# A change to a kernel

A Trainium2 kernel in raw Bass. Each change is traced through the code before it is run; then its result is given, and at the end why.

## The inputs

From the reference program:

~~~python
kernel_name = 'mk_xattn_ffn_d2_seqx_r4_6f47c1'
~~~

The reference program's inputs, by name, type and shape:

~~~text
x: float32 [16, 256, 512]
ctx_2048: float32 [16, 256, 512]
L0_xattn_Wi: float32 [1536, 16]
L0_xattn_bi: float32 [16]
L0_xattn_Wf: float32 [1536, 16]
L0_xattn_bf: float32 [16]
L0_xattn_ln_scale: float32 [512]
L0_ffn_gate_weight: float32 [32, 512]
L0_ffn_gate_up_proj: float32 [32, 384, 512]
L0_ffn_down_proj: float32 [32, 512, 192]
L0_ffn_merge_groups: int32 [32]
L0_ffn_dominant_experts: int32 [8]
L1_xattn_ssm_kernel: float32 [32, 512]
L1_xattn_D: float32 [32]
L1_ffn_gate_w: float32 [512, 7]
L1_ffn_expert_bias: float32 [7]
L1_ffn_shared_w1: float32 [1, 512, 512]
L1_ffn_shared_w2: float32 [1, 256, 512]
L1_ffn_routed_w1: float32 [7, 512, 512]
L1_ffn_routed_w2: float32 [7, 256, 512]
~~~

## The kernel

This version passes the check below. Parts that the changes do not touch are left out, as marked.

~~~python
import itertools
from contextlib import ExitStack
import concourse.bass as bass
from concourse import mybir
F32 = mybir.dt.float32
BF16 = mybir.dt.bfloat16
I32 = mybir.dt.int32
U32 = mybir.dt.uint32
F32R = mybir.dt.float32r
ALU = mybir.AluOpType
ACT = mybir.ActivationFunctionType
AX = mybir.AxisListType.X
P = 128
BANK = 512
class Producer:
    def __init__(self, sem, by):
        self.sem, self.by, self.count = sem, by, 0
    def mark(self, ins):
        ins.then_inc(self.sem, self.by)
        self.count += self.by
        return (self, self.count)
class Engine(Producer):
    def __init__(self, queue, sem):
        super().__init__(sem, 1)
        self.q, self.seen = queue, {}
    def wait(self, *marks):
        for source, count in marks:
            if self.seen.get(id(source), 0) < count:
                self.q.wait_ge(source.sem, count)
                self.seen[id(source)] = count
    def then(self, ins):
        m = self.mark(ins)
        self.wait(m)
        return m
class Bank:
    def __init__(self, tensor):
        self.t, self.read = tensor, ()
def run_together(*parts):
    live = [[g, n, 0] for g, n in parts]
    while live:
        live.sort(key=lambda r: r[2] / r[1])
        r = live[0]
        try:
            next(r[0])
            r[2] += 1
        except StopIteration:
            live.remove(r)
def build_program(nc, io, shapes, phases="ABCD"):
    B, S, D = shapes["x"]
    T = B * S
    KT = D // P
    NH = shapes["bi"][0]
    DH = D // NH
    NE, NG = shapes["gate_weight"][0], shapes["dominant"][0]
    FI = shapes["down_t"][1]
    JT = NG * FI // P
    CH, L = shapes["ssm"]
    HR = S // CH
    ER = shapes["gate_w"][1]
    FF = shapes["shared_w2"][0]
    CAP = max(1, int(1.0 * T / ER))
    TOKT = T // P
    ST = S // P
    BLK = 4
    NB = BLK * P
    EPS_LN, EPS_X = 1e-5, 1e-6
    ones_col = DH
    VW = DH + 1
    main = ExitStack()
    with main:
        def semaphore(name):
            return main.enter_context(nc.semaphore(name))
        pe = Engine(nc.tensor, semaphore("pe_progress"))
        dve = Engine(nc.vector, semaphore("dve_progress"))
        act = Engine(nc.scalar, semaphore("act_progress"))
        pool = Engine(nc.gpsimd, semaphore("pool_progress"))
        sp = Engine(nc.sync, semaphore("sp_progress"))
        engines = (pe, dve, act, pool, sp)
        lanes = {}
        def lane(name):
            if name not in lanes:
                lanes[name] = Producer(semaphore("dma_" + name), 16)
            return lanes[name]
        def load(name, out, in_, queue=sp, ins=None):
            return lane(name).mark(queue.q.dma_start(out, in_) if ins is None else ins)
        banks = [Bank(main.enter_context(nc.psum_tensor(f"bank{i}", [P, BANK], F32)))
                 for i in range(8)]
        def claim(bank):
            pe.wait(*bank.read)
            return bank.t
        def meet():
            marks = [(e, e.count) for e in engines if e.count] + [(l, l.count) for l in lanes.values()]
            for e in engines:
                e.wait(*marks)
        x2_d = nc.dram_tensor("x2_scratch", [T, D], F32)
        q3_d = nc.dram_tensor("xn3_t_scratch", [D, T], F32)
        xn2_d = nc.dram_tensor("xn2_scratch", [T, D], F32)
        x3_d = nc.dram_tensor("x3_scratch", [T, D], F32)
        slots_d = nc.dram_tensor("slots_scratch", [ER * (-(-CAP // 8) * 8), D + 8], F32)
        kpad_d = nc.dram_tensor("ssm_padded_scratch", [CH, P - 1 + L + 1], F32)
        def sbuf(ctx, name, shape, dt=F32):
            return ctx.enter_context(nc.sbuf_tensor(name, shape, dt))
        ident = sbuf(main, "ident", [P, P])
        ident_b = sbuf(main, "ident_b", [P, P], BF16)
        minus_half = sbuf(main, "minus_half", [P, 2 * NH])
        m_c = dve.then(dve.q.memset(ident[:, :], 0.0))
        m_c = dve.mark(dve.q.memset(minus_half[:, :], -0.5))
        pool.wait(m_c)
        consts = pool.then(pool.q.affine_select(out=ident[:, :], in_=ident[:, :], compare_op=ALU.not_equal,
                                                fill=1.0, base=0, pattern=[[-1, P]], channel_multiplier=1))
        pe.wait(consts)
        bn = sbuf(main, "bn", [P, BLK, 6])
        mv = sbuf(main, "mv", [P, BLK, 2])
        rstd = sbuf(main, "rstd", [P, BLK])
        def layernorm(src, dst, n, ready, dst_free=()):
            dve.wait(*ready)
            for i in range(n):
                dve.then(dve.q.bn_stats(bn[:, i, :], src[:, i, :]))
            for i in range(n):
                dve.then(dve.q.bn_aggr(mv[:, i, :], bn[:, i, :]))
            m = dve.then(dve.q.tensor_scalar(rstd[:, 0:n], mv[:, 0:n, 1], EPS_LN, None, ALU.add))
            pool.wait(m)
            m = pool.mark(pool.q.tensor_tensor(rstd[:, 0:n], rstd[:, 0:n], minus_half[:, 0:n], ALU.pow))
            dve.wait(m, *dst_free)
            for i in range(n):
                m = dve.mark(dve.q.tensor_scalar(dst[:, i, :], src[:, i, :], mv[:, i, 0:1],
                                                 rstd[:, i:i + 1], ALU.subtract, ALU.mult))
            dve.wait(m)
            return m
        def to_features(src_tile, dst, bank, evac, ready, dst_free=()):
            t = claim(bank)
            pe.wait(*ready)
            for k in range(KT):
                ins = pe.q.transpose(t[:, k * P:(k + 1) * P], src_tile[:, k * P:(k + 1) * P], ident[:, :])
            m = pe.mark(ins)
            evac.wait(m, *dst_free)
            v = t[:, :].rearrange("p (k n) -> p k n", k=KT)
            ins = (evac.q.tensor_copy(dst, v) if evac is dve else evac.q.copy(dst, v))
            m = evac.mark(ins)
            bank.read = (m,)
            return m
        def split(src, parts, ready, free=()):
            act.wait(*ready, *free)
            m = act.mark(act.q.copy(parts[0], src))
            dve.wait(m, *ready)
            return dve.mark(dve.q.tensor_tensor(parts[1], src, parts[0].bitcast(F32), ALU.subtract))
        def product(out, lhs, rhs, first, last):
            pe.q.matmul(out, lhs[0], rhs[0], start=first, stop=False)
            pe.q.matmul(out, lhs[0], rhs[1], start=False, stop=False)
            return pe.q.matmul(out, lhs[1], rhs[0], start=False, stop=last)
        GH = NG // 2
        JH = GH * FI // P
        NV = NH * VW
        both = ExitStack()
        with both:
            def sb(name, shape, dt=F32, ctx=both):
                return sbuf(ctx, name, shape, dt)
            dom = sb("dom", [1, NG], I32)
            w_gate = [sb(f"w_gate_{c}", [P, KT, GH * FI], F32R) for c in "hl"]
            w_up = [sb(f"w_up_{c}", [P, KT, GH * FI], F32R) for c in "hl"]
            w_down = [sb(f"w_down_{c}", [P, JH, D], F32R) for c in "hl"]
            of_group = sb("of_group", [3 * NE, NG, FI], BF16)
            sel = sb("sel", [3 * NE, T], BF16)
            xn_t = [sb(f"xn_t_{c}", [P, KT, S], F32R) for c in "hl"]
            xn2 = sb("xn2", [P, ST, D])
            th = [sb(f"th{i}", [P, S]) for i in range(2)]
            a_t = [sb(f"a_t_{c}", [P, JH, S], F32R) for c in "hl"]
# ... lines 168 to 171 left out
            xn2v = xn2_d[:, :].rearrange("(b t p) d -> b p t d", p=P, t=ST)
            def half_weights(half, stage):
                sp.wait(got_dom)
                for gl in range(GH):
                    g = half * GH + gl
                    e = sp.q.value_load(dom[0:1, g:g + 1], min_val=0, max_val=NE - 1)
                    expert_of[gl] = e
                    sp.wait(*free["stage"])
                    v = stage.rearrange("p (k n) -> p k n", k=KT)
                    got = load("stage", v, gu[bass.ds(e, 1)].rearrange("a p k n -> (a p) k n"))
# ... lines 182 to 188 left out
                for j0 in range(0, JH, per):
                    sp.wait(*free["stage"])
                    for row in range(j0 * P, (j0 + per) * P):
                        if row % P == 0 or row % FI == 0:
# ... lines 193 to 202 left out
            def merged_ffn(b, half, ready):
                ogr = of_group[:, :, :].rearrange("e g i -> e (g i)")
                for jl in range(JH):
                    J = half * JH + jl
                    cols = slice(jl * P, (jl + 1) * P)
                    b_gu = (b_gu0, b_gu1)[jl % 2]
                    t4, t5 = claim(b_gu)[:, 0:S], b_gu.t[:, S:2 * S]
                    pe.wait(weights_ready[half], *ready)
                    for t, w in ((t4, w_gate), (t5, w_up)):
                        for k in range(KT):
# ... lines 213 to 241 left out
            with one:
                def sb1(name, shape, dt=F32):
                    return sbuf(one, name, shape, dt)
                GW = 32 + NH
# ... lines 246 to 294 left out
                def load_batch(b):
                    if b >= B:
                        return
                    if b >= 3:
                        sp.wait(*stored[b - 3])
                    got["x", b] = load(f"x{b % 3}", x_t[b % 3][:, :, :], xr[b])
                    sp.wait(*free["c_raw"])
                    got["c", b] = load("c", c_raw[:, :, :], ctr[:, :, b * S:(b + 1) * S])
                    sp.wait(*free["v_raw"])
                    got["v", b] = load("v", v_raw[:, :, :], vr[b])
                load_batch(0)
                load("wif", wif_raw[:, :, :, :], io["w_if"].rearrange("(c k p) n -> p c k n", p=P, c=3))
                load("wif", b_if[0:NH, :], io["bi"].rearrange("(n a) -> n a", a=1))
                load("wif", b_if[32:32 + NH, :], io["bf"].rearrange("(n a) -> n a", a=1))
                got_wif = load("wif", ln_s[:, :], io["ln_scale"].rearrange("(a n) -> a n", a=1).broadcast_to([P, D]))
                got_dom = load("dom", dom[:, :], io["dominant"].rearrange("(a n) -> a n", a=1))
                load("router", wr_raw[:, :, :], io["gate_weight_t"].rearrange("(k p) n -> p k n", p=P))
                for c in range(3):
                    got_router = load("router", merge_i[c * NE:(c + 1) * NE, :], io["merge"].rearrange("(n a) -> n a", a=1))
                dve.q.memset(zero[:, :], 0.0)
                dve.q.memset(m3[:, :], 0.0)
# ... lines 316 to 320 left out
                pool.wait(m)
                pool.q.affine_select(out=ident_b[:, :], in_=ident_b[:, :], compare_op=ALU.not_equal, fill=1.0, base=0,
                                     pattern=[[-1, P]], channel_multiplier=1)
                for c in range(3):
                    pool.then(pool.q.affine_select(out=head_of[:, :], in_=head_of[:, :], compare_op=ALU.not_equal,
                                                   fill=1.0, base=-32 * c, pattern=[[-1, NH]], channel_multiplier=1))
                m = pool.mark(pool.q.iota(of_group[:, :, :], pattern=[[1, NG], [0, FI]], base=0,
                                          channel_multiplier=0, allow_small_or_imprecise_dtypes=True))
                pe.wait(m)
                act.wait(m)
                dve.wait(got_router, m)
                dve.then(dve.q.tensor_copy(merge_f[:, :], merge_i[:, :]))
                group_ready = dve.mark(dve.q.tensor_scalar(of_group[:, :, :], of_group[:, :, :], merge_f[:, 0:1], None,
                                                           ALU.is_equal))
                pe.wait(group_ready)
                router_ready = split(wr_raw[:, :, :], [p[:, :, :] for p in w_router], (got_router,))
                dve.wait(got_wif)
                m = dve.then(dve.q.tensor_tensor(wif_raw[:, 1, :, :], wif_raw[:, 1, :, :], wif_raw[:, 2, :, :], ALU.add))
                act.wait(m)
                for c in range(2):
                    for lo in (0, NH):
                        at_ = 32 if lo else 0
                        gates_w = split(wif_raw[:, c, :, lo:lo + NH], [p[:, c, :, at_:at_ + NH] for p in w_if], (m,))
                free["e"][1] = (gates_w, router_ready)
                x1_ready = {}
                def per_head(a):
                    return a[:, :, :].unsqueeze(3).broadcast_to([P, ST, NH, DH])
                g_tok = [sb1(f"g_tok{i}", [P, ST, NH]) for i in range(2)]
                en_tok = [sb1(f"en_tok{i}", [P, ST, NH]) for i in range(2)]
                at_ready = {}
                def operands(b):
                    x = x_t[b % 3]
                    ln = layernorm(x, xn, ST, (got["x", b],), free["xn"])
                    act.wait(got["c", b], *free["c_t"])
                    m = act.mark(act.q.copy(c_t[0][:, :, :], c_raw[:, :, :]))
                    pool.wait(m, got["c", b])
                    c_ready = pool.mark(pool.q.tensor_tensor(c_t[1][:, :, :], c_raw[:, :, :], c_t[0][:, :, :].bitcast(F32),
                                                             ALU.subtract))
                    free["c_raw"] = (c_ready,)
                    yield
                    for t in range(ST):
                        bank = (b_qk0, b_qk1)[t % 2]
                        tb = claim(bank)
                        pe.wait(ln)
                        for k in range(KT):
                            ins = pe.q.transpose(tb[:, k * P:(k + 1) * P], xn[:, t, k * P:(k + 1) * P], ident[:, :])
                        m = pe.mark(ins)
                        q_ready = split(tb[:, :].rearrange("p (k n) -> p k n", k=KT),
                                        [p[:, :, t * P:(t + 1) * P] for p in q_t], (m,), free["q_t"])
                        bank.read = (q_ready,)
                        yield
                    free["xn"] = (m,)
                    tb = claim(b_m)
                    pe.wait(gates_w, q_ready, c_ready)
                    for k in range(2 * KT):
                        src = q_t if k < KT else c_t
                        ins = product(tb[0:GW, 0:S], [p[:, k // KT, k % KT, :] for p in w_if],
                                      [p[:, k % KT, :] for p in src], k == 0, k == 2 * KT - 1)
                    m = pe.mark(ins)
                    dve.wait(m)
                    dve.q.tensor_scalar(fg[:, :], tb[32:32 + NH, 0:S], b_if[32:32 + NH, 0:1], None, ALU.add)
                    m = dve.then(dve.q.tensor_scalar(ig[:, :], tb[0:NH, 0:S], b_if[0:NH, 0:1], None, ALU.add))
                    b_m.read = (m,)
                    m = dve.mark(dve.q.scalar_tensor_tensor(la[:, :], fg[:, :], -1.0, fg[:, :], ALU.mult, ALU.max))
                    act.wait(m)
                    act.then(act.q.activation(la[:, :], la[:, :], ACT.Exp, scale=-1.0))
                    m = act.mark(act.q.activation(la[:, :], la[:, :], ACT.Ln, bias=1.0))
                    yield
                    dve.wait(m, *free["gm"])
                    dve.then(dve.q.scalar_tensor_tensor(la[:, :], fg[:, :], 0.0, la[:, :], ALU.min, ALU.subtract))
                    dve.then(dve.q.tensor_tensor_scan(fg[:, :], la[:, :], zero[:, :], 0.0, ALU.add, ALU.add))
                    dve.then(dve.q.tensor_tensor(gm[0:NH, :], ig[:, :], fg[:, :], ALU.subtract))
# ... lines 393 to 416 left out
                def values(b):
                    act.wait(got["v", b], *free["v3"])
                    m = act.mark(act.q.copy(v3[0][:, :, :], v_raw[:, :, :]))
                    pool.wait(m, got["v", b])
                    m = pool.then(pool.q.tensor_tensor(v_raw[:, :, :], v_raw[:, :, :], v3[0][:, :, :], ALU.subtract))
                    act.wait(m)
                    m = act.mark(act.q.copy(v3[1][:, :, :], v_raw[:, :, :]))
                    pool.wait(m)
                    v_ready = pool.mark(pool.q.tensor_tensor(v3[2][:, :, :], v_raw[:, :, :], v3[1][:, :, :], ALU.subtract))
                    free["v_raw"] = (v_ready,)
                    at_ready[b]["v"] = v_ready
                    load_batch(b + 1)
                QUADS = NH // 4
                done = {}
                def blocks_of(quad):
                    return e_t[quad % 3][:, :].rearrange("p (i a c) -> p i a c", i=4, a=3)
# ... lines 433 to 474 left out
                def high(b, quad):
                    e = e_t[quad % 3]
                    act.wait(done["scores", b, quad], *free["c3"])
                    m = act.mark(act.q.copy(c3[0][:, :], e[:, :]))
                    pool.wait(m, done["scores", b, quad])
                    done["rest", b, quad] = pool.mark(pool.q.tensor_tensor(e[:, :], e[:, :], c3[0][:, :], ALU.subtract))
                def middle(b, quad):
                    act.wait(done["rest", b, quad])
                    done["middle", b, quad] = act.mark(act.q.copy(c3[1][:, :], e_t[quad % 3][:, :]))
                def low(b, quad):
                    dve.wait(done["middle", b, quad])
                    m = dve.mark(dve.q.tensor_tensor(c3[2][:, :], e_t[quad % 3][:, :], c3[1][:, :], ALU.subtract))
                    free["e"][quad % 3] = (m,)
                    done["parts", b, quad] = m
                def weighted_values(b, quad):
# ... lines 490 to 501 left out
                    free["c3"] = free["v3"] = (m,)
                    act.wait(m, *free["h_t"])
                    m = act.mark(act.q.copy(h_t[:, :, quad * 4:quad * 4 + 4, :], hv))
                    b_h.read = done["h", b] = (m,)
# ... lines 506 to 524 left out
                def attention(b):
                    yield from operands(b)
                    values(b)
                    for s in range(QUADS + 1):
                        yield from stages(b, s)
# ... lines 530 to 566 left out
                def first_half(b):
                    x = x_t[b % 3]
                    ln = layernorm(x, xn2, ST, (x1_ready[b],), free["xn2"])
                    sp.wait(ln)
                    xn_saved = load("xn2s", xn2v[b], xn2[:, :, :])
                    for i in range(ST):
# ... lines 573 to 636 left out
                    for done in merged_ffn(b, 0, (xt, m)):
# ... lines 638 to 643 left out
                        yield
                    sp.wait(m)
                    stored[b] = (load(f"x2s{b % 3}", x2v[b], x[:, :, :]),)
                    yield
                def weights_first():
                    weights_ready[0] = yield from half_weights(0, stage)
                free["tok"] = [(), ()]
                def rest_of(b):
                    yield from attention_end(b)
                    yield from first_half(b)
# ... lines 654 to 666 left out
            with two:
                def sb2(name, shape, dt=F32):
                    return sbuf(two, name, shape, dt)
# ... lines 670 to 681 left out
                def fetch(b):
                    if b >= B:
                        return
                    sp.wait(*xl_free[b % 2])
                    got2["n", b] = load(f"xl{b % 2}", xl[b % 2][:, :, :], xn2v[b])
                    sp.wait(*xp_free[b % 3])
                    got2["x", b] = load(f"xp{b % 3}", xp[b % 3][:, :, :], x2v[b])
                def turn(b):
                    for i in range(ST):
                        bank = (b_qk1, b_m)[i % 2]
                        t = claim(bank)
                        pe.wait(got2["n", b])
                        for k in range(KT):
                            ins = pe.q.transpose(t[:, k * P:(k + 1) * P], xl[b % 2][:, i, k * P:(k + 1) * P], ident[:, :])
                        m = pe.mark(ins)
                        xt2[b] = split(t[:, :].rearrange("p (k n) -> p k n", k=KT),
                                       [p[:, :, i * P:(i + 1) * P] for p in xn_t2[b % 2]], (m,), t2_free[b % 2])
                        bank.read = (xt2[b],)
                    xl_free[b % 2] = (m,)
                def finish(b, ready):
                    nonlocal xn3_free
                    xb = xp[b % 3]
                    sp.wait(ready)
                    st = load(f"x2f{b % 3}", x2v[b], xb[:, :, :])
                    xp_free[b % 3] = (st,)
                    ln = layernorm(xb, xn3, ST, (ready,), xn3_free)
                    act.wait(*t3_free[b % 2])
                    for i in range(ST):
                        m = to_features(xn3[:, i, :], xn3_t[b % 2][:, :, i * P:(i + 1) * P], (b_qk0, b_h)[i % 2], act, (ln,))
                    xn3_free = (m,)
                    sp.wait(m)
                    t3_free[b % 2] = (load(f"q3_{b % 2}", q3_d[:, b * S:(b + 1) * S].rearrange("(k p) n -> p k n", p=P),
                                           xn3_t[b % 2][:, :, :]),)
                fetch(0)
                fetch(1)
                turn(0)
                before = None
                for b in range(B):
                    xn_t = xn_t2[b % 2]
                    n = i = 0
                    for done in merged_ffn(b, 1, (xt2[b],)):
                        n += 1
                        if n == 1 and b + 1 < B:
                            turn(b + 1)
                        if n == 3 and before:
                            finish(*before)
                        if n == 4:
                            fetch(b + 2)
                        if done:
                            bank, mm = done
                            dve.wait(mm, got2["x", b])
                            m = dve.mark(dve.q.tensor_tensor(xp[b % 3][:, i, :], xp[b % 3][:, i, :], bank.t[:, :], ALU.add))
                            bank.read = (m,)
                            i += 1
                    t2_free[b % 2] = free["xn_t"]
                    before = (b, m)
                finish(*before)
        meet()
        cc = ExitStack()
        HB = B // 2
        HT = HB * S
        NP_ = HR * (HR // 2) + HR // 2
        with cc:
            def sb(name, shape, dt=F32):
                return sbuf(cc, name, shape, dt)
            ssm = sb("ssm", [CH, P + L])
            dskip = sb("dskip", [CH, 1])
            cr = sb("cr", [P, KT, HT])
            qo = sb("qo", [P, KT, HT])
            toep = [sb(f"toep{i}", [P, L]) for i in range(3)]
            kx = sb("kx", [P, KT, HB, 12])
            kv = [sb(f"kv{i}", [P, KT, HB, NP_]) for i in range(2)]
            qx = sb("qx", [P, KT, HB, 16])
            yf = sb("yf", [P, KT, HB, HR, HR])
            x3 = [sb(f"x3_{i}", [P, D]) for i in range(2)]
            x2l = [sb(f"x2l{i}", [P, D]) for i in range(2)]
            m = dve.mark(dve.q.memset(ssm[:, :], 0.0))
            sp.wait(m)
            load("ssm", ssm[:, P - 1:P - 1 + L], io["ssm"][:, :])
            m = load("ssm", dskip[:, :], io["skip"].rearrange("(n a) -> n a", a=1))
            dve.wait(m)
            m = dve.then(dve.q.tensor_scalar(ssm[:, P - 1:P], ssm[:, P - 1:P], dskip[:, 0:1], None, ALU.add))
            sp.wait(m)
            kpad = load("ssm", kpad_d[:, :], ssm[:, :])
            sp.wait(kpad)
            ct = io["ctx_rev"].rearrange("(k p) n -> p k n", p=P)
            qd = q3_d[:, :].rearrange("(k p) n -> p k n", p=P)
            toep_read = [(), (), ()]
            kx_free = qx_free = yf_free = ()
            kv_free = [(), ()]
            conv_banks, tr_banks = banks[0:4], banks[4:6]
            x3_free = [(), ()]
            x2l_free = [(), ()]
            out_stored = ()
            for half in range(2):
                cols = slice(half * HT, (half + 1) * HT)
                sp.wait(*kx_free, *qx_free)
                for k in range(KT):
                    got_cr = load("cr", cr[:, k, :], ct[:, k, cols])
                sp.wait(*out_stored)
                for k in range(KT):
                    got_q = load("qo", qo[:, k, :], qd[:, k, cols])
                cv = cr[:, :, :].rearrange("p k (b h i) -> p k b h i", b=HB, i=HR)
                qv = qo[:, :, :].rearrange("p k (b h i) -> p k b h i", b=HB, i=HR)
                for h in range(CH):
                    n = half * CH + h
                    sp.wait(*toep_read[n % 3])
                    row = kpad_d[h:h + 1, :]
                    src = bass.AP(row.tensor, row.offset, [[1, P], [1, L]])
                    got_t = load(f"toep{n % 3}", toep[n % 3][:, :], src)
                    kvn = kv[n % 2]
                    pool.wait(got_cr, *kx_free)
                    pool.q.tensor_copy(kx[:, :, :, 0:8], cv[:, :, :, h, :])
                    pool.then(pool.q.tensor_copy(kx[:, :, :, 8:12], cv[:, :, :, h, 0:4]))
                    pool.wait(*kv_free[n % 2])
                    for d in range(5):
                        w = HR if d < 4 else HR // 2
                        m_kv = pool.mark(pool.q.tensor_tensor(kvn[:, :, :, d * HR:d * HR + w], kx[:, :, :, 0:w],
                                                              kx[:, :, :, d:d + w], ALU.mult))
                    pool.wait(m_kv)
                    kx_free = (m_kv,)
                    dve.wait(got_q, *qx_free)
                    dve.q.tensor_copy(qx[:, :, :, 0:8], qv[:, :, :, h, :])
                    m_qx = dve.mark(dve.q.tensor_copy(qx[:, :, :, 8:15], qv[:, :, :, h, 0:7]))
                    pe.wait(got_t, m_kv)
                    for o in range(KT):
                        t = claim(conv_banks[o])
                        for k in range(o + 1):
                            ins = pe.q.matmul(t[:, 0:HB * NP_], toep[n % 3][:, (o - k) * P:(o - k + 1) * P],
                                              kvn[:, k, :, :].rearrange("p b c -> p (b c)"),
                                              start=(k == 0), stop=(k == o))
                        m_y = pe.mark(ins)
                        y = t[:, 0:HB * NP_].rearrange("p (b c) -> p b c", b=HB)
                        act.wait(m_y, *yf_free)
                        f = yf[:, o]
                        act.q.copy(f[:, :, 0:4, :].rearrange("p b d j -> p b (d j)"), y[:, :, 0:32])
                        for w in range(2):
                            act.q.copy(f[:, :, 4, 4 * w:4 * w + 4], y[:, :, 32:36])
                        for d in range(5, 8):
                            c = 8 - d
                            act.q.copy(f[:, :, d, 0:c], y[:, :, c * 8 + d:c * 8 + 8])
                            m_f = act.mark(act.q.copy(f[:, :, d, c:8], y[:, :, c * 8:c * 8 + 8 - c]))
                        conv_banks[o].read = (m_f,)
                        dve.wait(m_f, m_qx)
                        base = qx[:, o, :, :]
                        win = bass.AP(base.tensor, base.offset, [list(base.ap[0]), [16, HB], [1, 8], [1, 8]])
                        dve.then(dve.q.tensor_tensor(f, f, win, ALU.mult))
                        m_o = dve.then(dve.q.tensor_reduce(qv[:, o, :, h, :], f.rearrange("p b d j -> p b j d"), AX, ALU.add))
                    toep_read[n % 3] = (m_y,)
                    kv_free[n % 2] = (m_y,)
                    yf_free = (m_o,)
                    qx_free = (m_o,)
                for i in range(HT // P):
                    g = half * (HT // P) + i
                    s = i % 2
                    sp.wait(*x2l_free[s])
                    got = load(f"x2l{s}", x2l[s][:, :], x2_d[g * P:(g + 1) * P, :])
                    t = claim(tr_banks[s])
                    pe.wait(m_o)
                    for k in range(KT):
                        ins = pe.q.transpose(t[:, k * P:(k + 1) * P], qo[:, k, i * P:(i + 1) * P], ident[:, :])
                    m = pe.mark(ins)
                    dve.wait(m, got, *x3_free[s])
                    m = dve.mark(dve.q.tensor_tensor(x3[s][:, :], x2l[s][:, :], t[:, :], ALU.add))
                    tr_banks[s].read = x2l_free[s] = (m,)
                    sp.wait(m)
                    st = load(f"x3s{s}", x3_d[g * P:(g + 1) * P, :], x3[s][:, :])
                    x3_free[s] = (st,)
                out_stored = ((pe, pe.count),)
        meet()
        dd = ExitStack()
        with dd:
            def sb(name, shape, dt=F32, ctx=dd):
                return sbuf(ctx, name, shape, dt)
            FT = FF // P
            SPAD = -(-CAP // 8) * 8
            HALF = SPAD // 2
            N7 = ER * TOKT
            NBLK = T // NB
            w1_raw = sb("w1_raw", [P, KT, 2 * FF])
            w2_raw = sb("w2_raw", [P, FT, D])
            w1s = [[sb(f"w1_{i}_{c}", [P, KT, 2 * FF], F32R) for c in "hl"] for i in range(2)]
            w2s = [[sb(f"w2_{i}_{c}", [P, FT, D], F32R) for c in "hl"] for i in range(1)] * 2
            xt = [sb(f"xt_{c}", [P, KT, NB], F32R) for c in "hl"]
            sg = [sb(f"sg{i}", [P, NB]) for i in range(2)]
            pr = sb("pr", [P, NB])
            at = [sb(f"at_{c}", [P, FT, NB], F32R) for c in "hl"]
            gw = [sb(f"gw_{c}", [P, KT, ER], F32R) for c in "hl"]
            raw_free, w_free, xt_free, at_free = (), [(), ()], (), ()
            w2_free = ()
            pr_free = ()
            sg_free = [(), ()]
            w_order = [(io["shared_w1"], io["shared_w2"])] + [(io["routed_w1"][e], io["routed_w2"][e]) for e in range(ER)]
            split_done = {}
            def expert_weights(n):
                nonlocal raw_free
                s = n % 2
                a, c = w_order[n]
                sp.wait(*raw_free)
                load("wraw", w1_raw[:, :, :], a.rearrange("(k p) n -> p k n", p=P))
                got = load("wraw", w2_raw[:, :, :], c.rearrange("(k p) n -> p k n", p=P))
                for k in range(KT):
                    m = split(w1_raw[:, k, :], [w[:, k, :] for w in w1s[s]], (got,), w_free[s])
                    yield
                for f in range(FT):
                    m = split(w2_raw[:, f, :], [w[:, f, :] for w in w2s[s]], (got,), w2_free)
                    yield
                split_done[n] = m
                raw_free = (m,)
            def ffn_hidden(n, c0, w, ready):
                nonlocal pr_free
                s = n % 2
                pe.wait(split_done[n], *ready)
# ... lines 895 to 914 left out
            with tok:
# ... lines 916 to 921 left out
                before = sb("before", [P, ER, ER], ctx=tok)
# ... lines 923 to 938 left out
                base = sb("base", [P, ER], ctx=tok)
# ... lines 940 to 953 left out
                BIG = 1 << 20
# ... lines 955 to 961 left out
                act.wait(consts)
                sp.wait(consts)
                for s0 in range(0, ER * SPAD, P):
                    n = min(P, ER * SPAD - s0)
# ... lines 966 to 972 left out
                def transposed(i, j, ready):
                    bank = banks[4 + i % 2]
                    t = claim(bank)
                    pe.wait(*ready)
                    for k in range(KT):
                        ins = pe.q.transpose(t[:, k * P:(k + 1) * P], rows[:, i, k * P:(k + 1) * P], ident[:, :])
                    m = pe.mark(ins)
                    v = t[:, :].rearrange("p (k n) -> p k n", k=KT)
                    m = split(v, [p[:, :, j * P:(j + 1) * P] for p in xt], (m,), xt_free)
                    bank.read = (m,)
                    return m
# ... lines 984 to 987 left out
                for blk in range(NBLK):
                    for j in range(BLK):
                        i = blk * BLK + j
                        sp.wait(*x3_free[i % 3])
                        gx = load(f"x3l{i % 3}", x3i[i % 3][:, :], x3_d[i * P:(i + 1) * P, :])
                        ln = layernorm(x3i[i % 3][:, :].unsqueeze(1), rows[:, i:i + 1, 0:D], 1, (gx,))
# ... lines 994 to 1010 left out
                def route():
# ... lines 1012 to 1040 left out
                    def per_expert(a):
                        return a[:, :].unsqueeze(2).broadcast_to([P, ER, TOKT])
                    def flat(a):
                        return a[:, :, :].rearrange("p e t -> p (e t)")
                    def count(limit, op, into):
                        dve.then(dve.q.tensor_tensor(into[:, :, :], score[:, :, :], per_expert(limit), op))
                        m = dve.then(dve.q.tensor_reduce(cnt[:, :], into[:, :, :], AX, ALU.add))
                        t = claim(b_lg)
                        pe.wait(m)
                        m = pe.mark(pe.q.matmul(t[:, 0:ER], ones[:, :], cnt[:, :], start=True, stop=True))
                        return t, m
# ... lines 1052 to 1108 left out
                def shared():
                    nonlocal xt_free, at_free
                    for blk in range(NBLK):
# ... lines 1112 to 1117 left out
                        for j in range(BLK):
                            i = blk * BLK + j
                            sp.wait(*x3_free[i % 3])
                            gx = load(f"x3l{i % 3}", x3i[i % 3][:, :], x3_d[i * P:(i + 1) * P, :])
                            bank = banks[2 * (j % 2)]
# ... lines 1123 to 1130 left out
                            bank.read = (mo,)
                            sp.wait(mo)
                            st = load(f"xo{i % 3}", io["out"][i * P:(i + 1) * P, :], x3i[i % 3][:, :])
                            x3_free[i % 3] = (st,)
# ... lines 1135 to 1146 left out
            with ex_:
                NT = -(-SPAD // P)
                xg = [sb(f"xg{i}", [P, D + 8], ctx=ex_) for i in range(2 * NT)]
                yg = [sb(f"yg{i}", [P, D], ctx=ex_) for i in range(3)]
                xt = [sb(f"xte_{c}", [P, KT, SPAD], F32R, ctx=ex_) for c in "hl"]
                at = [sb(f"ate_{c}", [P, FT, SPAD], F32R, ctx=ex_) for c in "hl"]
# ... lines 1153 to 1157 left out
                def fetch(e):
                    for i in range(NT):
                        n = min(P, SPAD - i * P)
                        q = (e % 2) * NT + i
                        sp.wait(*xg_free[q])
                        got_g[e, i] = load(f"xg{q}", xg[q][0:n, :], slots_d[e * SPAD + i * P:e * SPAD + i * P + n, :])
                fetch(0)
# ... lines 1165 to 1210 left out
def kernel(**inputs):
# ... lines 1212 to 1215 left out
    B, S, D = a["x"].shape
    T = B * S
    NH = a["L0_xattn_bi"].shape[0]
# ... lines 1219 to 1238 left out
    io = {k: nc.dram_tensor("in_" + k, list(v.shape), mybir.dt.from_np(v.dtype), kind="ExternalInput").ap()
          for k, v in arrays.items()}
    io["out"] = nc.dram_tensor("out_x", [T + 128, D], F32, kind="ExternalOutput").ap()
# ... lines 1242 to 1248 left out
~~~

## The check

Each version is built for the chip and then run in the instruction-level simulator with its race detector on. The run must end, and the outputs must be finite and agree with the reference within bounds. A version can fail by a data race, a semaphore race, a deadlock, NaN or inf, wrong values, a read of memory that it has not written, or a refusal by the build. The simulator fills memory that was never written with NaN and refuses most reads of bytes that still belong to an earlier tile.

## Change 1, to the kernel above

~~~diff
--- before.py
+++ after.py
@@ -83,8 +83,8 @@
             return lanes[name]
         def load(name, out, in_, queue=sp, ins=None):
             return lane(name).mark(queue.q.dma_start(out, in_) if ins is None else ins)
-        banks = [Bank(main.enter_context(nc.psum_tensor(f"bank{i}", [P, BANK], F32)))
-                 for i in range(8)]
+        psum = main.enter_context(nc.psum_tensor("psum", [P, 8 * BANK], F32))
+        banks = [Bank(psum[:, i * BANK:(i + 1) * BANK]) for i in range(8)]
         def claim(bank):
             pe.wait(*bank.read)
             return bank.t
@@ -109,6 +109,16 @@
         consts = pool.then(pool.q.affine_select(out=ident[:, :], in_=ident[:, :], compare_op=ALU.not_equal,
                                                 fill=1.0, base=0, pattern=[[-1, P]], channel_multiplier=1))
         pe.wait(consts)
+        lag0 = sbuf(main, "lag0", [CH, 2])
+        pad = sbuf(main, "pad", [CH, P])
+        got = load("kpad", lag0[:, 0:1], io["ssm"][:, 0:1])
+        got = load("kpad", lag0[:, 1:2], io["skip"].rearrange("(n a) -> n a", a=1))
+        dve.then(dve.q.memset(pad[:, :], 0.0))
+        dve.wait(got)
+        m = dve.mark(dve.q.tensor_tensor(pad[:, P - 1:P], lag0[:, 0:1], lag0[:, 1:2], ALU.add))
+        sp.wait(m)
+        load("kpad", kpad_d[:, 0:P], pad[:, :])
+        load("kpad", kpad_d[:, P:P - 1 + L], io["ssm"][:, 1:L])
         bn = sbuf(main, "bn", [P, BLK, 6])
         mv = sbuf(main, "mv", [P, BLK, 2])
         rstd = sbuf(main, "rstd", [P, BLK])
@@ -739,115 +749,141 @@
         meet()
         cc = ExitStack()
         HB = B // 2
-        HT = HB * S
         NP_ = HR * (HR // 2) + HR // 2
+        UNITS = 2 * CH
         with cc:
             def sb(name, shape, dt=F32):
                 return sbuf(cc, name, shape, dt)
-            ssm = sb("ssm", [CH, P + L])
-            dskip = sb("dskip", [CH, 1])
-            cr = sb("cr", [P, KT, HT])
-            qo = sb("qo", [P, KT, HT])
-            toep = [sb(f"toep{i}", [P, L]) for i in range(3)]
-            kx = sb("kx", [P, KT, HB, 12])
-            kv = [sb(f"kv{i}", [P, KT, HB, NP_]) for i in range(2)]
+            cr = sb("cr", [P, KT, T])
+            qo = sb("qo", [P, KT, T])
+            toep_raw = [sb(f"toep_raw{i}", [P, L]) for i in range(2)]
+            toep = [[sb(f"toep{i}_{c}", [P, L], F32R) for c in "hl"] for i in range(2)]
+            kx = sb("kx", [P, KT * HB, 12])
+            kv_raw = [sb(f"kv_raw{i}", [P, KT * HB, NP_]) for i in range(2)]
+            kv = [[sb(f"kv{i}_{c}", [P, KT * HB, NP_], F32R) for c in "hl"] for i in range(2)]
             qx = sb("qx", [P, KT, HB, 16])
-            yf = sb("yf", [P, KT, HB, HR, HR])
+            yf = [sb(f"yf{i}", [P, KT, HB, HR, HR]) for i in range(2)]
             x3 = [sb(f"x3_{i}", [P, D]) for i in range(2)]
             x2l = [sb(f"x2l{i}", [P, D]) for i in range(2)]
-            m = dve.mark(dve.q.memset(ssm[:, :], 0.0))
-            sp.wait(m)
-            load("ssm", ssm[:, P - 1:P - 1 + L], io["ssm"][:, :])
-            m = load("ssm", dskip[:, :], io["skip"].rearrange("(n a) -> n a", a=1))
-            dve.wait(m)
-            m = dve.then(dve.q.tensor_scalar(ssm[:, P - 1:P], ssm[:, P - 1:P], dskip[:, 0:1], None, ALU.add))
-            sp.wait(m)
-            kpad = load("ssm", kpad_d[:, :], ssm[:, :])
-            sp.wait(kpad)
             ct = io["ctx_rev"].rearrange("(k p) n -> p k n", p=P)
             qd = q3_d[:, :].rearrange("(k p) n -> p k n", p=P)
-            toep_read = [(), (), ()]
-            kx_free = qx_free = yf_free = ()
-            kv_free = [(), ()]
-            conv_banks, tr_banks = banks[0:4], banks[4:6]
-            x3_free = [(), ()]
-            x2l_free = [(), ()]
-            out_stored = ()
+            raw_read, toep_ready, toep_read = [(), ()], {}, [(), ()]
+            kx_read, kv_raw_read, kv_read, yf_read = (), [(), ()], [(), ()], [(), ()]
+            products, parts_ready, convolved = {}, {}, {}
+            got_cr, got_q, got_t = {}, {}, {}
+            def fetch_toep(h):
+                sp.wait(*raw_read[h % 2])
+                row = kpad_d[h:h + 1, :]
+                got_t[h] = load(f"toep{h % 2}", toep_raw[h % 2][:, :], bass.AP(row.tensor, row.offset, [[1, P], [1, L]]))
+            def split_toep(h):
+                toep_ready[h] = split(toep_raw[h % 2][:, :], [p[:, :] for p in toep[h % 2]], (got_t[h],), toep_read[h % 2])
+                raw_read[h % 2] = (toep_ready[h],)
+            def pair_products(n):
+                nonlocal kx_read
+                h, half = n // 2, n % 2
+                c = cr[:, :, half * HB * S:(half + 1) * HB * S].rearrange("p k (b h i) -> p k b h i",
+                                                                               b=HB, i=HR)
+                x = kx[:, :, :].rearrange("p (k b) i -> p k b i", k=KT)
+                act.wait(got_cr[half], *kx_read)
+                act.q.copy(x[:, :, :, 0:HR], c[:, :, :, h, :])
+                m = act.mark(act.q.copy(x[:, :, :, HR:12], c[:, :, :, h, 0:4]))
+                pool.wait(m, *kv_raw_read[n % 2])
+                base = kx[:, :, :]
+                near = bass.AP(base.tensor, base.offset, [list(base.ap[0]), [12, KT * HB], [1, 4], [1, HR]])
+                out = kv_raw[n % 2][:, :, 0:4 * HR].rearrange("p n (d i) -> p n d i", d=4)
+                pool.q.tensor_tensor(out, kx[:, :, 0:HR].unsqueeze(2).broadcast_to([P, KT * HB, 4, HR]), near, ALU.mult)
+                products[n] = pool.mark(pool.q.tensor_tensor(kv_raw[n % 2][:, :, 4 * HR:], kx[:, :, 0:4], kx[:, :, 4:8], ALU.mult))
+                kx_read = (products[n],)
+            def split_products(n):
+                raw, (hi, lo) = kv_raw[n % 2], kv[n % 2]
+                act.wait(products[n], *kv_read[n % 2])
+                m = act.mark(act.q.copy(hi[:, :, :], raw[:, :, :]))
+                pool.wait(m, products[n])
+                parts_ready[n] = pool.mark(pool.q.tensor_tensor(lo[:, :, :], raw[:, :, :], hi[:, :, :].bitcast(F32), ALU.subtract))
+                kv_raw_read[n % 2] = (parts_ready[n],)
+            def convolve(n):
+                h = n // 2
+                w = toep[h % 2]
+                pe.wait(toep_ready[h], parts_ready[n])
+                for o in range(KT):
+                    t = claim(banks[(n % 2) * KT + o])
+                    for k in range(o + 1):
+                        ins = product(t[:, 0:HB * NP_], [p[:, (o - k) * P:(o - k + 1) * P] for p in w],
+                                      [p[:, k * HB:(k + 1) * HB, :].rearrange("p b c -> p (b c)") for p in kv[n % 2]],
+                                      k == 0, k == o)
+                convolved[n] = pe.mark(ins)
+                kv_read[n % 2] = toep_read[h % 2] = (convolved[n],)
+            def sum_pairs(n):
+                h, half = n // 2, n % 2
+                f = yf[n % 2]
+                y = psum[:, (n % 2) * KT * BANK:(n % 2 + 1) * KT * BANK].rearrange("p (o c) -> p o c", o=KT)[
+                    :, :, 0:HB * NP_].rearrange("p o (b c) -> p o b c", b=HB)
+                act.wait(convolved[n], *yf_read[n % 2])
+                act.q.copy(f[:, :, :, 0:4, :].rearrange("p o b d j -> p o b (d j)"), y[:, :, :, 0:32])
+                for w in range(2):
+                    act.q.copy(f[:, :, :, 4, 4 * w:4 * w + 4], y[:, :, :, 32:36])
+                for d in range(5, 8):
+                    c = 8 - d
+                    act.q.copy(f[:, :, :, d, 0:c], y[:, :, :, c * 8 + d:c * 8 + 8])
+                    m_f = act.mark(act.q.copy(f[:, :, :, d, c:8], y[:, :, :, c * 8:c * 8 + 8 - c]))
+                for o in range(KT):
+                    banks[(n % 2) * KT + o].read = (m_f,)
+                qv = qo[:, :, half * HB * S:(half + 1) * HB * S].rearrange("p k (b h i) -> p k b h i", b=HB, i=HR)
+                dve.wait(got_q[half])
+                dve.q.tensor_copy(qx[:, :, :, 0:8], qv[:, :, :, h, :])
+                m = dve.mark(dve.q.tensor_copy(qx[:, :, :, 8:15], qv[:, :, :, h, 0:7]))
+                dve.wait(m, m_f)
+                base = qx[:, :, :, :]
+                win = bass.AP(base.tensor, base.offset, [list(base.ap[0]), [16, KT * HB], [1, 8], [1, 8]])
+                fv = f[:, :, :, :, :].rearrange("p o b d j -> p (o b) d j")
+                dve.then(dve.q.tensor_tensor(fv, fv, win, ALU.mult))
+                m = dve.then(dve.q.tensor_reduce(qv[:, :, :, h, :], f[:, :, :, :, :].rearrange("p o b d j -> p o b j d"),
+                                                 AX, ALU.add))
+                yf_read[n % 2] = (m,)
+                return m
+            fetch_toep(0)
             for half in range(2):
-                cols = slice(half * HT, (half + 1) * HT)
-                sp.wait(*kx_free, *qx_free)
+                cols = slice(half * HB * S, (half + 1) * HB * S)
                 for k in range(KT):
-                    got_cr = load("cr", cr[:, k, :], ct[:, k, cols])
-                sp.wait(*out_stored)
+                    got_cr[half] = load(f"cr{half}", cr[:, k, cols], ct[:, k, cols])
+            for half in range(2):
+                cols = slice(half * HB * S, (half + 1) * HB * S)
                 for k in range(KT):
-                    got_q = load("qo", qo[:, k, :], qd[:, k, cols])
-                cv = cr[:, :, :].rearrange("p k (b h i) -> p k b h i", b=HB, i=HR)
-                qv = qo[:, :, :].rearrange("p k (b h i) -> p k b h i", b=HB, i=HR)
-                for h in range(CH):
-                    n = half * CH + h
-                    sp.wait(*toep_read[n % 3])
-                    row = kpad_d[h:h + 1, :]
-                    src = bass.AP(row.tensor, row.offset, [[1, P], [1, L]])
-                    got_t = load(f"toep{n % 3}", toep[n % 3][:, :], src)
-                    kvn = kv[n % 2]
-                    pool.wait(got_cr, *kx_free)
-                    pool.q.tensor_copy(kx[:, :, :, 0:8], cv[:, :, :, h, :])
-                    pool.then(pool.q.tensor_copy(kx[:, :, :, 8:12], cv[:, :, :, h, 0:4]))
-                    pool.wait(*kv_free[n % 2])
-                    for d in range(5):
-                        w = HR if d < 4 else HR // 2
-                        m_kv = pool.mark(pool.q.tensor_tensor(kvn[:, :, :, d * HR:d * HR + w], kx[:, :, :, 0:w],
-                                                              kx[:, :, :, d:d + w], ALU.mult))
-                    pool.wait(m_kv)
-                    kx_free = (m_kv,)
-                    dve.wait(got_q, *qx_free)
-                    dve.q.tensor_copy(qx[:, :, :, 0:8], qv[:, :, :, h, :])
-                    m_qx = dve.mark(dve.q.tensor_copy(qx[:, :, :, 8:15], qv[:, :, :, h, 0:7]))
-                    pe.wait(got_t, m_kv)
-                    for o in range(KT):
-                        t = claim(conv_banks[o])
-                        for k in range(o + 1):
-                            ins = pe.q.matmul(t[:, 0:HB * NP_], toep[n % 3][:, (o - k) * P:(o - k + 1) * P],
-                                              kvn[:, k, :, :].rearrange("p b c -> p (b c)"),
-                                              start=(k == 0), stop=(k == o))
-                        m_y = pe.mark(ins)
-                        y = t[:, 0:HB * NP_].rearrange("p (b c) -> p b c", b=HB)
-                        act.wait(m_y, *yf_free)
-                        f = yf[:, o]
-                        act.q.copy(f[:, :, 0:4, :].rearrange("p b d j -> p b (d j)"), y[:, :, 0:32])
-                        for w in range(2):
-                            act.q.copy(f[:, :, 4, 4 * w:4 * w + 4], y[:, :, 32:36])
-                        for d in range(5, 8):
-                            c = 8 - d
-                            act.q.copy(f[:, :, d, 0:c], y[:, :, c * 8 + d:c * 8 + 8])
-                            m_f = act.mark(act.q.copy(f[:, :, d, c:8], y[:, :, c * 8:c * 8 + 8 - c]))
-                        conv_banks[o].read = (m_f,)
-                        dve.wait(m_f, m_qx)
-                        base = qx[:, o, :, :]
-                        win = bass.AP(base.tensor, base.offset, [list(base.ap[0]), [16, HB], [1, 8], [1, 8]])
-                        dve.then(dve.q.tensor_tensor(f, f, win, ALU.mult))
-                        m_o = dve.then(dve.q.tensor_reduce(qv[:, o, :, h, :], f.rearrange("p b d j -> p b j d"), AX, ALU.add))
-                    toep_read[n % 3] = (m_y,)
-                    kv_free[n % 2] = (m_y,)
-                    yf_free = (m_o,)
-                    qx_free = (m_o,)
-                for i in range(HT // P):
-                    g = half * (HT // P) + i
-                    s = i % 2
-                    sp.wait(*x2l_free[s])
-                    got = load(f"x2l{s}", x2l[s][:, :], x2_d[g * P:(g + 1) * P, :])
-                    t = claim(tr_banks[s])
-                    pe.wait(m_o)
-                    for k in range(KT):
-                        ins = pe.q.transpose(t[:, k * P:(k + 1) * P], qo[:, k, i * P:(i + 1) * P], ident[:, :])
-                    m = pe.mark(ins)
-                    dve.wait(m, got, *x3_free[s])
-                    m = dve.mark(dve.q.tensor_tensor(x3[s][:, :], x2l[s][:, :], t[:, :], ALU.add))
-                    tr_banks[s].read = x2l_free[s] = (m,)
-                    sp.wait(m)
-                    st = load(f"x3s{s}", x3_d[g * P:(g + 1) * P, :], x3[s][:, :])
-                    x3_free[s] = (st,)
-                out_stored = ((pe, pe.count),)
+                    got_q[half] = load(f"qo{half}", qo[:, k, cols], qd[:, k, cols])
+            fetch_toep(1)
+            split_toep(0)
+            pair_products(0)
+            split_products(0)
+            pair_products(1)
+            for n in range(UNITS + 1):
+                if n < UNITS:
+                    convolve(n)
+                if n + 1 < UNITS:
+                    split_products(n + 1)
+                if n + 2 < UNITS:
+                    pair_products(n + 2)
+                if n > 0:
+                    m_o = sum_pairs(n - 1)
+                if n % 2 == 0 and n // 2 + 1 < CH:
+                    split_toep(n // 2 + 1)
+                    if n // 2 + 2 < CH:
+                        fetch_toep(n // 2 + 2)
+            x3_free, x2l_free = [(), ()], [(), ()]
+            for g in range(TOKT):
+                s = g % 2
+                sp.wait(*x2l_free[s])
+                got = load(f"x2l{s}", x2l[s][:, :], x2_d[g * P:(g + 1) * P, :])
+                bank = banks[g % 4]
+                t = claim(bank)
+                pe.wait(m_o)
+                for k in range(KT):
+                    ins = pe.q.transpose(t[:, k * P:(k + 1) * P], qo[:, k, g * P:(g + 1) * P], ident[:, :])
+                m = pe.mark(ins)
+                dve.wait(m, got, *x3_free[s])
+                m = dve.mark(dve.q.tensor_tensor(x3[s][:, :], x2l[s][:, :], t[:, :], ALU.add))
+                bank.read = x2l_free[s] = (m,)
+                sp.wait(m)
+                x3_free[s] = (load(f"x3s{s}", x3_d[g * P:(g + 1) * P, :], x3[s][:, :]),)
         meet()
         dd = ExitStack()
         with dd:
~~~

### Trace

1. The diff, hunk by hunk.
- Hunk 1: eight `bank{i}` PSUM tensors become one `psum` [P, 8*BANK], and each `Bank.t` is a 512-column slice.
- Hunk 2: `lag0` [CH, 2] and `pad` [CH, P] join the `main` scope. Lane `kpad` carries four DMAs, the last two writing `kpad_d`.
- Hunk 3: the convolution phase is rewritten. `cr`/`qo` hold all T columns. `toep_raw`, `toep`, `kv_raw`, `kv` and `yf` have two slots, while `kx` and `qx` have one. Banks 0-3 serve even units and 4-7 odd units; matmuls use F32R parts; `ssm`, `dskip` and `HT` go; the transposes move to the end over banks 0-3.

2. PSUM slices. One bank is 512 fp32, or 2 KiB; eight make 16 KiB, exactly the partition. Slice i starts at i*2048 bytes, so each matmul stays inside one bank. Printed users index the slice (`claim(b_gu)[:, 0:S]`, `t[:, :].rearrange(...)`, `bank.t[:, :]`), forms that a view also accepts. Users in left-out lines are not guessed at.

3. Is every read `kpad_d` column written? The Toeplitz read `[[1, P], [1, L]]` reaches P-1+L-1 = P+L-2. `kpad_d[:, 0:P]` covers 0..P-1, and `kpad_d[:, P:P-1+L]` covers P..P+L-2 with L-1 values, matching `io["ssm"][:, 1:L]`. Column P+L-1 stays unwritten and unread. Column P-1 holds ssm[0]+skip, as before.

4. Order of those four DMAs. The first two bring `kpad` to 32, and `dve.wait(got)` waits for 32. Neither later DMA can be issued before `sp.wait(m)`, which follows that wait, so no other increment meets it. The memset of `pad` is waited through `dve.then`. The final count of 64 is in `lanes`, so the `meet()` before the phase waits for it on every engine. The Trainium skill's "DMA: Bandwidth & Descriptors" says only the full count means landed; both waits use the full count. The old local `sp.wait(kpad)` is therefore replaced by `meet()`. The new add has both inputs at partition 0.

5. Space. `pad` and `lag0` add 520 bytes to every phase; the totals there cannot be formed from printed lines. In the rewritten phase, `cr` and `qo` cost 2*KT*T*4 bytes. KT is 4 if D equals BANK; T=2048 would give 64 KiB in total, with about 45 KiB for the rest at HB=4. The printed inputs make T 4096 and HB 8, so `cr` and `qo` take 128 KiB, and a small risk remains.

6. `pair_products`. In kx[n*12 + ...], `near` reads d+i with d 0..3 and i 0..7, at most 10, inside 12. Column d*8+i receives kx[i]*kx[i+d]; columns 32..35 receive kx[0:4]*kx[4:8]. These are the old formulas. Each operand has at most three free dimensions, fitting the three-dimensional tensor_tensor layout, and all are in SBUF, as Pool requires.

7. Can ACT overwrite `kx` early? For n=1, `act.wait(got_cr[half], *kx_read)` waits for products[0], marked on the second Pool product. Each Q7 core takes its share in order and both products read its own partitions, so that mark covers the first. Four `cr{half}` loads give 64, and the mark kept is the last. Closed.

8. `kv_raw` slots. Unit 2 writes slot 0 at trip n=0 after `pool.wait(m, *kv_raw_read[0])`, holding parts_ready[0]. That Pool mark follows a wait on ACT's hi copy, so both readers of unit 0 are finished. Unit 3 in slot 1 waits for parts_ready[1], set by `split_products(1)` just before unit 2's products at trip 0. This works.

9. `kv` slots. At n=1, `split_products(2)` writes slot 0; `act.wait(products[n], *kv_read[n % 2])` holds convolved[0]. Pool's lo write follows ACT's mark, so it inherits that wait. PE waits for `parts_ready[n]`, which covers hi through Pool's wait. The subtraction reads `hi.bitcast(F32)` and writes F32R, the same operand kinds as the printed `c_t` split.

10. Toeplitz slots.
- Trip 0: `split_toep(1)` fills slot 1, then `fetch_toep(2)` refills raw slot 0 after toep_ready[0], a DVE mark following ACT's.
- Trip 2: `split_toep(2)` overwrites slot 0. Has convolve(2) replaced the needed mark? It uses h=1 and sets `toep_read[1]`; slot 0 still holds convolved[1], its last reader.
- Trip 4: convolve(4) needs toep_ready[2], made at trip 2.
- Trip UNITS-2: n//2+1 equals CH, so nothing is split. At trip UNITS only `sum_pairs(UNITS-1)` runs.
Each raw slot has its own lane, with the earlier load waited on before reuse.

11. Could ACT read banks under PE? At trip 2, convolve(2) claims banks 0-3, whose `read` is m_f of `sum_pairs(0)` from trip 1. Then `sum_pairs(1)` reads banks 4-7 after convolved[1]. convolve(3) reclaims 4-7 after that m_f. The PE mark is on the last matmul, and "TensorE: Matmul & The Clock Gate" in the Trainium skill says MATMULs complete in program order. One ACT instruction spans four banks; "Advanced Engine Details and Errata" in the Trainium skill allows multi-bank reads. DVE touches no PSUM in this loop.

12. PSUM groups. For o=0, k=0, `product` issues start=True, False, False with stop last; for o=3 only k=0 starts. Each group owns its bank, so no start clears another. HB*36 columns fit as before (144 at HB=4).

13. `sum_pairs` shapes. y is p,o,b,c with steps 512 and 36; ACT copies have three free dimensions. d=5 gives c=3, reading 29..31 and 24..28, the old mapping. The multiply folds (o b): yf step 64 and qx step 16 both fold uniformly. The reduce input is p,o,b,j,d, four free dimensions, against the old three. Does it fit? o and b have steps HB*64 and 64 and can fold. The output p,k,b,i has three. No printed line contradicts legality.

14. `yf`, `qx` and `qo`. ACT's yf write at unit n waits for the reduce of n-2. DVE rewrites `qx` only after the previous reduce was waited on through `dve.then`. `dve.wait(m, m_f)` precedes the window read, and the maximum index 14 is written. Row h of `qo` is copied before the reduce overwrites it; `got_q[half]` is the full 64.

15. Can the queues deadlock? Every wait names a mark returned by an instruction traced earlier, in both the loop and the prologue; such waits cannot form a cycle.

16. Tail. `pe.wait(m_o)` uses the last reduce, already waited on by DVE after all earlier ones. Banks g%4 are claimed with m_f or the last add. x2l slots wait for the add and x3 slots for their store. For g=2, both slot-0 waits name g=0 marks.

17. Precision. The dropped lo*lo term is tiny and is dropped likewise in the printed projections. Later routing could amplify a near tie, but no line shows one.

18. Weighing. No certain fault appears. The riskiest new access is the four-bank ACT read beside PE writes, closed by `banks[(n % 2) * KT + o].read = (m_f,)` with `claim`. Residual risks are the four-free-dimension reduce, unseen `bank.t` users, space and routing ties. The expected result is a pass.

Verdict before the run: it passes the check (chance of passing: 82 in 100).

### Result

The version was refused by the build.

~~~text
ValueError: Your last dimension for in_ssm ap.ap=[[512, 32]] isn't contiguous! This results in O(n) DMAs for 1 element each. Fix or silence with `dma_start(..., allow_slow_non_contiguous=True)` or `with nc.allow_non_contiguous_dma(reason=...)`, which add [1, 1] padding
  line 1281, in kernel: build_program(nc, io, shapes)
  line 114, in build_program: got = load("kpad", lag0[:, 0:1], io["ssm"][:, 0:1])
  line 85, in load: return lane(name).mark(queue.q.dma_start(out, in_) if ins is None else ins)
~~~

## Trying a fix

The message refuses the source pattern of `in_ssm`, [[512, 32]]: 32 elements, each 512 elements after the last. Line 114, added by change 1, brings it about: `io["ssm"][:, 0:1]` takes one column of the [CH, L] input, so the width-one dimension vanishes and the row pitch becomes the last step. The passing version loaded whole rows there. A repair can read a contiguous run from each row and still supply lag zero; a run of two columns does so, and the add keeps using only column 0. The next load aims the skip at one column of a wider SBUF tensor, a possible second case of the slip; a [CH, 1] tensor restores the form that passed. Both `kpad_d` stores move contiguous rows and can stay.

~~~diff
--- before.py
+++ after.py
@@ -112,9 +112,10 @@
         lag0 = sbuf(main, "lag0", [CH, 2])
         pad = sbuf(main, "pad", [CH, P])
-        got = load("kpad", lag0[:, 0:1], io["ssm"][:, 0:1])
-        got = load("kpad", lag0[:, 1:2], io["skip"].rearrange("(n a) -> n a", a=1))
+        dskip = sbuf(main, "dskip", [CH, 1])
+        got = load("kpad", lag0[:, :], io["ssm"][:, 0:2])
+        got = load("kpad", dskip[:, :], io["skip"].rearrange("(n a) -> n a", a=1))
         dve.then(dve.q.memset(pad[:, :], 0.0))
         dve.wait(got)
-        m = dve.mark(dve.q.tensor_tensor(pad[:, P - 1:P], lag0[:, 0:1], lag0[:, 1:2], ALU.add))
+        m = dve.mark(dve.q.tensor_tensor(pad[:, P - 1:P], lag0[:, 0:1], dskip[:, :], ALU.add))
         sp.wait(m)
         load("kpad", kpad_d[:, 0:P], pad[:, :])
~~~

The source pattern becomes 32 rows of two adjacent elements, so its last step is 1, and the skip load has its former shape. The lane still carries two loads before the wait for 32 and two stores after it. The new tensor adds 4 bytes per partition before any padding. The refusal came early in the build, so later parts are untried: the four-free-dimension reduce, the space of the T-wide `cr` and `qo`, and left-out users of `Bank.t`. A pass is likelier than not. Chance of passing: 74 in 100.

The patched version was refused by the build.

~~~text
AssertionError: ran out of SBUF while allocating tensor g_tok0 (dt.float32[128, 2, 16]); need 128B, have 32B (base=229312, top=229344)
  line 1282, in kernel: build_program(nc, io, shapes)
  line 359, in build_program: g_tok = [sb1(f"g_tok{i}", [P, ST, NH]) for i in range(2)]
  line 255, in sb1: return sbuf(one, name, shape, dt)
  line 102, in sbuf: return ctx.enter_context(nc.sbuf_tensor(name, shape, dt))
~~~

### A second try, on top of the first

The first fault is gone: the build passed the `kpad` loads, and a second fault that it hid now shows. `g_tok0` needs 128 bytes per partition, and 32 remain between base 229312 and top 229344. The two `g_tok` and two `en_tok` tensors need 512 in all, so 480 are missing. Change 1 put `pad`, 512 bytes, and `lag0`, 8, into `main`, which lives through every phase; the first try's `dskip` added 4 more. The passing version had none of these there. Nothing reads them after the `kpad_d` stores, so a repair can give their bytes back. A scope closed before `bn` does that, provided every engine first waits for both stores, since later tensors reuse the bytes; `meet()` supplies that wait.

~~~diff
--- before.py
+++ after.py
@@ -110,15 +110,18 @@
                                                 fill=1.0, base=0, pattern=[[-1, P]], channel_multiplier=1))
         pe.wait(consts)
-        lag0 = sbuf(main, "lag0", [CH, 2])
-        pad = sbuf(main, "pad", [CH, P])
-        dskip = sbuf(main, "dskip", [CH, 1])
-        got = load("kpad", lag0[:, :], io["ssm"][:, 0:2])
-        got = load("kpad", dskip[:, :], io["skip"].rearrange("(n a) -> n a", a=1))
-        dve.then(dve.q.memset(pad[:, :], 0.0))
-        dve.wait(got)
-        m = dve.mark(dve.q.tensor_tensor(pad[:, P - 1:P], lag0[:, 0:1], dskip[:, :], ALU.add))
-        sp.wait(m)
-        load("kpad", kpad_d[:, 0:P], pad[:, :])
-        load("kpad", kpad_d[:, P:P - 1 + L], io["ssm"][:, 1:L])
+        early = ExitStack()
+        with early:
+            lag0 = sbuf(early, "lag0", [CH, 2])
+            pad = sbuf(early, "pad", [CH, P])
+            dskip = sbuf(early, "dskip", [CH, 1])
+            got = load("kpad", lag0[:, :], io["ssm"][:, 0:2])
+            got = load("kpad", dskip[:, :], io["skip"].rearrange("(n a) -> n a", a=1))
+            dve.then(dve.q.memset(pad[:, :], 0.0))
+            dve.wait(got)
+            m = dve.mark(dve.q.tensor_tensor(pad[:, P - 1:P], lag0[:, 0:1], dskip[:, :], ALU.add))
+            sp.wait(m)
+            load("kpad", kpad_d[:, 0:P], pad[:, :])
+            load("kpad", kpad_d[:, P:P - 1 + L], io["ssm"][:, 1:L])
+            meet()
         bn = sbuf(main, "bn", [P, BLK, 6])
         mv = sbuf(main, "mv", [P, BLK, 2])
~~~

With the scope closed, `main` holds the same SBUF tensors as in the passing version, so the first phase fits again. `meet()` makes every engine wait for `kpad` at 64 and for the last marks, so no later write meets a store still reading `pad`. No wait in it names a future mark. The rewritten convolution phase has not yet been built; its four-free-dimension reduce and the unseen `Bank.t` users keep a pass short of certain. Chance of passing: 77 in 100.

The patched version passed the check.

The last run confirms that returning the scratch bytes lets the build finish and that the program agrees with the reference; it was not run on a chip. The patch cures both faults for the check. `meet()` orders more than the bytes need. Only the store from `pad` reads those bytes, and the other goes from DRAM to DRAM; but both raise the semaphore of lane `kpad`, so as written, of that lane's counts, only 64 shows that the store from `pad` has landed. Overlap of both stores with later work is given up.

## Why change 1 failed

Two build rules decide. A DMA pattern's last dimension has to be contiguous unless the code allows otherwise, as the first message says; the Trainium skill's "DMA: Bandwidth & Descriptors" gives the reason, one descriptor per element. The earlier kernel was protected by loading `io["ssm"][:, :]` whole. The second rule is that tensors alive together have to fit in a partition: there, `ssm` and `dskip` lived only in the `cc` scope.

On a chip. The build refuses this version, so no program exists and nothing reaches a chip.

The trace in hindsight. Steps 3 and 4 missed the first fault. Step 3 checked which `kpad_d` columns are written, and step 4 checked the order ("The first two bring `kpad` to 32") and the start partition of the add's inputs. Neither wrote the load's pattern as steps and counts, though `CH, L = shapes["ssm"]` and the slice `0:1` were enough to raise the contiguity question.

Step 5 came near the second fault: it counted 520 bytes added to every phase and said that the totals could not be formed from printed lines. It then worked out only the rewritten phase, while the phase that ran out was the earlier one that allocates `g_tok`. Without the 4 bytes of `dskip`, space would still have been short there.

Step 18 listed "the four-free-dimension reduce, unseen `bank.t` users, space and routing ties" as residual risks and no DMA pattern. Space was a real fault. The patched version leaves the convolution code unchanged and passed with it, so the reduce was no fault in the simulator. The semaphore counts of 32 and then 64 and the column ranges in step 3 hold on recount.

To carry over. When a change adds a DMA, write its pattern on each DRAM side as steps and counts with size-1 dimensions dropped. If the last remaining step is more than 1, expect this builder to refuse it unless the code carries the explicit allowance. Give scratch tensors the shortest scope that their readers permit: bytes added to an outer scope count in every phase inside it.
